# Start-up reordering in the graph and expert kernel: agg clearing, target computation, raw-group normalisation and the miss check

A Trainium2 kernel in raw Bass, reviewed for correctness before it was run.

## The reference

~~~python
import numpy as np
import jax
import jax.numpy as jnp
def _softmax(x, axis=-1):
    return jax.nn.softmax(x, axis=axis)
def _gelu(x):
    return jax.nn.gelu(x, approximate=True)
def _silu(x):
    return jax.nn.silu(x)
def _sigmoid(x):
    return jax.nn.sigmoid(x)
def _layernorm(x, axis=-1, eps=1e-05):
    m = jnp.mean(x, axis=axis, keepdims=True)
    v = jnp.var(x, axis=axis, keepdims=True)
    return (x - m) / jnp.sqrt(v + eps)
def _scatter_add(tgt, idx, src, axis=0):
    return tgt.at[idx].add(src)
def _segment_sum(src, seg, n):
    return jax.ops.segment_sum(src, seg, n)
kernel_name = 'mk_gnn_ffn_d1_gnn_r8_a15924'
def setup_inputs(seed: int=0):
    np.random.seed(seed)
    _w = jnp.asarray
    def _rec_inputs():
        import jax
        import jax.numpy as jnp
        _gk = jax.random.key(seed)
        x = -0.0003713 + 1 * jax.random.normal(jax.random.fold_in(_gk, 1), (6250, 256), jnp.float32)
        src = jax.random.randint(jax.random.fold_in(_gk, 2), (100000,), 0, 6250, jnp.int32)
        dst = jnp.minimum((6250 * jax.random.uniform(jax.random.fold_in(_gk, 3), (100000,)) ** 2.0).astype(jnp.int32), 49999)
        _o = jnp.argsort(dst, stable=True)
        src = src[_o]
        dst = dst[_o]
        return (x, src, dst)
    x, src, dst = _rec_inputs()
    def _L0_gnn_setup():
        import jax, jax.numpy as jnp
        import numpy as np
        N_NODES = 6250
        N_EDGES = 100000
        D_IN = 256
        D_OUT = 256
        key = jax.random.key(seed)
        k_feat, k_src, k_dst, k_ws, k_wn, k_b = jax.random.split(key, 6)
        feat = jax.random.normal(k_feat, (N_NODES, D_IN), dtype=jnp.float32)
        src = jax.random.randint(k_src, (N_EDGES,), 0, N_NODES)
        dst = jax.random.randint(k_dst, (N_EDGES,), 0, N_NODES)
        scale = 1.0 / np.sqrt(D_IN)
        W_self = jax.random.normal(k_ws, (D_IN, D_OUT), dtype=jnp.float32) * scale
        W_neigh = jax.random.normal(k_wn, (D_IN, D_OUT), dtype=jnp.float32) * scale
        b = jnp.zeros((D_OUT,), dtype=jnp.float32)
        return {'feat': feat, 'W_self': W_self, 'W_neigh': W_neigh, 'b': b, 'src': src, 'dst': dst}
    _L0_gnn_all = _L0_gnn_setup()
    _L0_gnn_in = {k: v for k, v in _L0_gnn_all.items() if k in ('W_self', 'W_neigh', 'b')}
    del _L0_gnn_all
    def _L0_ffn_setup():
        import jax, jax.numpy as jnp
        import numpy as np
        E = 8
        K = 2
        D = 256
        H = 512
        DOUT = 256
        EPS = 1e-05
        key = jax.random.key(seed)
        ks = jax.random.split(key, 9)
        s = 0.02
        return {'x': jax.random.normal(ks[0], (4, 1024, D), jnp.float32), 'gamma': 1.0 + 0.05 * jax.random.normal(ks[1], (D,), jnp.float32), 'beta': 0.05 * jax.random.normal(ks[2], (D,), jnp.float32), 'Wr': 0.01 * jax.random.normal(ks[3], (D, E), jnp.float32), 'br': jnp.zeros((E,), jnp.float32), 'W1': s * jax.random.normal(ks[4], (E, D, H), jnp.float32), 'b1': s * jax.random.normal(ks[5], (E, H), jnp.float32), 'W2': s * jax.random.normal(ks[6], (E, H, DOUT), jnp.float32), 'b2': s * jax.random.normal(ks[7], (E, DOUT), jnp.float32)}
    _L0_ffn_all = _L0_ffn_setup()
    _L0_ffn_in = {k: v for k, v in _L0_ffn_all.items() if k in ('gamma', 'beta', 'Wr', 'br', 'W1', 'b1', 'W2', 'b2')}
    del _L0_ffn_all
    return {'x': x, 'src': src, 'dst': dst, 'L0_gnn_W_self': _L0_gnn_in['W_self'], 'L0_gnn_W_neigh': _L0_gnn_in['W_neigh'], 'L0_gnn_b': _L0_gnn_in['b'], 'L0_ffn_gamma': _L0_ffn_in['gamma'], 'L0_ffn_beta': _L0_ffn_in['beta'], 'L0_ffn_Wr': _L0_ffn_in['Wr'], 'L0_ffn_br': _L0_ffn_in['br'], 'L0_ffn_W1': _L0_ffn_in['W1'], 'L0_ffn_b1': _L0_ffn_in['b1'], 'L0_ffn_W2': _L0_ffn_in['W2'], 'L0_ffn_b2': _L0_ffn_in['b2']}
def reference(x, src, dst, L0_gnn_W_self, L0_gnn_W_neigh, L0_gnn_b, L0_ffn_gamma, L0_ffn_beta, L0_ffn_Wr, L0_ffn_br, L0_ffn_W1, L0_ffn_b1, L0_ffn_W2, L0_ffn_b2):
    import jax
    import jax.numpy as jnp
    def _L0_gnn_ref(feat, W_self, W_neigh, b, src, dst):
        import jax, jax.numpy as jnp
        import numpy as np
        N_NODES = 6250
        N_EDGES = 100000
        D_IN = 256
        D_OUT = 256
        n = feat.shape[0]
        msg = feat[src]
        agg = jax.ops.segment_sum(msg, dst, num_segments=n)
        deg = jax.ops.segment_sum(jnp.ones_like(dst, dtype=feat.dtype), dst, num_segments=n)
        h_neigh = agg / jnp.maximum(deg, 1.0)[:, None]
        out = feat @ W_self + h_neigh @ W_neigh + b
        return out
    def _L0_ffn_ref(x, gamma, beta, Wr, br, W1, b1, W2, b2):
        import jax, jax.numpy as jnp
        import numpy as np
        E = 8
        K = 2
        D = 256
        H = 512
        DOUT = 256
        EPS = 1e-05
        mu = jnp.mean(x, axis=-1, keepdims=True)
        var = jnp.mean(jnp.square(x - mu), axis=-1, keepdims=True)
        xn = (x - mu) * jax.lax.rsqrt(var + EPS) * gamma + beta
        logits = jnp.einsum('bsd,de->bse', xn, Wr) + br
        top_vals, top_idx = jax.lax.top_k(logits, K)
        w = jax.nn.softmax(top_vals, axis=-1)
        w_full = jnp.einsum('bsk,bske->bse', w, jax.nn.one_hot(top_idx, E, dtype=w.dtype))
        y = jnp.zeros(x.shape[:-1] + (DOUT,), x.dtype)
        for e in range(E):
            h = jax.nn.gelu(jnp.einsum('bsd,dh->bsh', xn, W1[e]) + b1[e], approximate=False)
            y_e = jnp.einsum('bsh,hd->bsd', h, W2[e]) + b2[e]
            y = y + y_e * w_full[..., e, None]
        return y
    x = x + _L0_gnn_ref(_layernorm(x, axis=-1), L0_gnn_W_self, L0_gnn_W_neigh, L0_gnn_b, src, dst)
    x = x + _L0_ffn_ref(_layernorm(x, axis=-1)[None], L0_ffn_gamma, L0_ffn_beta, L0_ffn_Wr, L0_ffn_br, L0_ffn_W1, L0_ffn_b1, L0_ffn_W2, L0_ffn_b2)[0]
    return x
_drawn_inputs = setup_inputs
def setup_inputs(seed=0):
    import zlib
    import numpy as np
    out = dict(_drawn_inputs(seed))
    spreads = {'L0_gnn_b': (0.0, 0.1), 'L0_ffn_br': (0.0, 0.1)}
    factors = {'L0_ffn_gamma': 8.0, 'L0_ffn_beta': 6.89, 'L0_ffn_b1': 8.0, 'L0_ffn_b2': 6.081}
    for name, (base, spread) in spreads.items():
        noise = np.random.default_rng([zlib.crc32(name.encode()), seed]).standard_normal(out[name].shape)
        drawn = base * np.exp(spread * noise) if base else spread * noise
        out[name] = jnp.asarray(drawn.astype(out[name].dtype))
    for name, factor in factors.items():
        out[name] = (out[name] * factor).astype(out[name].dtype)
    return out
~~~

## The kernel before

This version passed the check below.

Parts that the change does not touch are left out, as marked.

~~~python
import math
from contextlib import ExitStack
import concourse.bass as bass
from concourse import mybir
P = 128
F32 = mybir.dt.float32
I32 = mybir.dt.int32
U32 = mybir.dt.uint32
ALU = mybir.AluOpType
ACT = mybir.ActivationFunctionType
AX = mybir.AxisListType
EPS = 1e-5
GT = 4
GS = 4
ROWS_AHEAD = 4
LC = 7
CHUNKS = (3, *[LC] * 6, 4)
AHEAD = 5
XF = 3
XP = 6
XR = 9
XW = 3
XY = 6
CONSTS = 16
EMPTY = 18
SHARE = 17 * P
RAW = 7
CLEARED = (8, 30)
DENSE_BLOCKS = (0, 3, 6, 9, 18, 47)
DENSE_GAP = (1.25, 2.3)
MERGE_CLAIMS = ((28, 12), (32, 16), (36, 20), (40, 24), (44, 28))
LAST_CLAIM = 40
MERGES_BESIDE = (3, 3, 3, 2, 2, 2, 2, 2)
TILES_BEHIND = 2
MERGE_BUFFERS = 15
MERGE_SEMS = 4
STAGE_BUFFERS = 3
FIRST_LIST = 8
LIST_STEP = 4
FINISH_GAP = (3.45, 3.18)
TILE_GAP = 1.75
BLOCK_STEPS = {"turn": (0, 0), "copy": (1, 0), "product": (2, 1), "x1": (3, 1), "root": (3, 1), "normal": (4, 2),
               "store": (4, 2), "second": (5, 2), "turn_normal": (5, 3), "copy_normal": (6, 3), "router": (7, 4),
               "choose": (8, 4), "shares": (8, 4), "place": (9, 5), "slots": (10, 5), "count": (11, 6), "list": (12, 6),
               "scatter": (13, 7)}
TILE_STEPS = {"turn": (0, 0), "copy": (1, 0), "hidden": (2, 1), "bias": (3, 1), "gelu": (3, 1), "result": (4, 2),
              "weigh": (5, 2), "store": (7, 4), "add": (9, 5)}
DENSE_STEPS = {"hidden": (0, 0), "bias": (1, 0), "gelu": (1, 0), "result": (2, 1), "sum": (3, 1)}
def plan(NB, NG, NE):
    done_at = []
    for n in range(NB - 1):
        g = int((NG * GT * P * math.sqrt((NB - 1 - n) / NB) - 1024) // (GT * P))
        done_at.append(NG - 1 - max(g, 0))
    done_at.append(NG - 1)
# ... lines 55 to 114 left out
def build(nc, x, src, dst, w_self, w_neigh, b_gnn, gamma, beta, w_r, b_r, w1, b1, w2, b2, out):
    NP, D = x.shape
    NB = NP // P
    NT = src.shape[1]
    NG = NT // GT
    DK = D // P
    NE, _, H = w1.shape
    HK = H // P
    R = D + 1
    NJ_ALL = (2 * NP + NE * (P - 1)) // P
    CAP = 3 * SHARE
    FILLS = NE * SHARE // (2 * P)
    first_of = [sum(CHUNKS[:c]) for c in range(len(CHUNKS) + 1)]
    LC_N = len(CHUNKS)
# ... lines 129 to 131 left out
    NJ = len(list_of)
    EARLY = NE * len(DENSE_BLOCKS)
    UNITS = EARLY + NJ
    STAGE_MERGES = len([at for n, tiles, at in merges if at is not None])
# ... lines 136 to 147 left out
    DENSE = max(block_at["router"][NB - 1], tile_at["hidden"][-1] + 1)
    END = max(tile_at["add"][-1] + 1, DENSE + NE + 1)
    table = nc.dram_tensor("feature_table", [NP, D], F32, kind="Internal").ap()
    expert_out = nc.dram_tensor("expert_out", [NE * CAP + EMPTY * P, D], F32, kind="Internal").ap()
    rows_tab = nc.dram_tensor("expert_rows", [NE * CAP + EMPTY * P, R], F32, kind="Internal").ap()
# ... lines 153 to 155 left out
    with ExitStack() as ctx:
        def sb(name, shape, dt=F32):
            return ctx.enter_context(nc.sbuf_tensor(name, shape, dt))
        def sem(name):
            return ctx.enter_context(nc.semaphore(name))
        bank = [ctx.enter_context(nc.psum_tensor(f"bank{i}", [P, 512], F32)) for i in range(8)]
# ... lines 162 to 344 left out
        LAST = NB - 1
# ... lines 346 to 378 left out
        def _(sp):
# ... lines 380 to 390 left out
            for c in range(LC_N):
                s = slice(first_of[c], first_of[c + 1])
                sp.wait_ge(feat_ready, first_of[c + 1])
                sp.dma_start(table_v[:, s, :], xs[:, s, :]).then_inc(table_out, 16)
            sp.wait_ge(consts, CONSTS)
            sp.dma_start(out[NP:NP + P, :], empty_row[:, 0:D]).then_inc(trash_out, 16)
            sp.wait_ge(table_out, 16 * LC_N)
            sp.dma_start(ws_sb[:, :, :], w_self.rearrange("(k p) n -> p k n", p=P)).then_inc(small_in, 16)
            sp.dma_start(wn_sb[:, :, :], w_neigh.rearrange("(k p) n -> p k n", p=P)).then_inc(small_in, 16)
            sp.dma_start(bg_sb[:, :], b_gnn.broadcast_to([P, D])).then_inc(small_in, 16)
            sp.dma_start(wr_sb[:, :, :], w_r.rearrange("(k p) n -> p k n", p=P)).then_inc(small_in, 16)
            sp.dma_start(br_sb[:, :], b_r.broadcast_to([P, NE])).then_inc(small_in, 16)
            sp.dma_start(gb_sb[:, 0, :], gamma).then_inc(small_in, 16)
            sp.dma_start(gb_sb[:, 1, :], beta).then_inc(small_in, 16)
# ... lines 405 to 419 left out
            def close_lists(S, n_lists):
                sp.wait_ge(S.listed, n_lists)
                for e0 in range(0, NE, 4):
                    ends = load_values(mybir.EngineType.SP, end_i[0:1, e0:e0 + 4], NE * CAP - P, **unchecked)
                    for end in ends:
                        sp.dma_start(rows_tab[bass.ds(end, P), :], empty_row[:, :]).then_inc(S.ends_out, 16)
                sp.wait_ge(S.ends_out, 16 * NE)
            def load_early_w1(u):
# ... lines 428 to 455 left out
            for t in range(END):
# ... lines 457 to 460 left out
                if t == 2 * HK + 1:
                    sp.wait_ge(summed, t)
                    sp.dma_start(b1_sb[:, :, :], b1).then_inc(w2_in, 16)
                    sp.dma_start(b2_sb[:, :, :], b2.broadcast_to([P, NE * D]).rearrange("p (e d) -> p e d", e=NE)).then_inc(w2_in, 16)
                if 2 * HK + 2 <= t < 2 * HK + 2 + EMPTY:
                    i = t - (2 * HK + 2)
                    sp.dma_start(rows_tab[NE * SHARE + i * P:NE * SHARE + (i + 1) * P, :], empty_row[:, :]).then_inc(trash_out, 16)
                for i in range(FILLS):
                    if t == 2 * HK + 2 + i // 2:
                        two = expert_out[2 * P * i:2 * P * (i + 1), :].rearrange("(p c) d -> p c d", c=2)
                        sp.dma_start(two, empty_row[:, 0:D].unsqueeze(1).broadcast_to([P, 2, D])).then_inc(trash_out, 16)
                for j in tiles_in(t, "store"):
                    store_rows(main, j)
# ... lines 474 to 501 left out
            sp.wait_ge(d_sum, 2 * (EARLY + NE))
            sp.dma_start(nodes(out, 0), agg[:, 0, 0:D]).then_inc(d_out, 16)
            for k in range(STAGE_BUFFERS):
                sp.wait_ge(x_in[k], 16 * (merge_buffer.count(k) + 1))
# ... lines 506 to 508 left out
            with sp.If(n_miss > 0):
                sp.dma_start(dst_i[:, :], dst).then_inc(dst_in, 16)
                sp.wait_ge(edges_done, 1)
                for i in range(EMPTY):
                    sp.dma_start(rows_tab[NE * CAP + i * P:NE * CAP + (i + 1) * P, :], empty_row[:, :]).then_inc(trash_out, 16)
                load_nodes(again, 0, 0)
                with sp.Fori(1, NB) as n:
# ... lines 516 to 534 left out
        def _(pool):
# ... lines 536 to 541 left out
            precise = {"allow_small_or_imprecise_dtypes": True}
            pool.memset(ones[:, :], 1.0).then_inc(consts, 1)
            pool.iota(iota[:, :], [[1, P]], base=0, channel_multiplier=0, **precise).then_inc(consts, 1)
            pool.iota(iota_p[:, :], [[0, 1]], base=0, channel_multiplier=1, **precise).then_inc(consts, 1)
            pool.iota(caps[:, :], [[SHARE, NE + 1]], base=0, channel_multiplier=0, **precise).then_inc(consts, 1)
            pool.iota(rows_128[:, :], [[P, P]], base=0, channel_multiplier=0, **precise).then_inc(consts, 1)
            pool.memset(half[:, :], 0.5).then_inc(consts, 1)
            pool.memset(signs[:, 0:1], 0.5).then_inc(consts, 1)
            pool.memset(signs[:, 1:2], -0.5).then_inc(consts, 1)
            pool.memset(eps_1[:, :], EPS).then_inc(consts, 1)
            pool.memset(eps_2[:, :], EPS * EPS).then_inc(consts, 1)
            pool.memset(empty_row[:, :], 0.0).then_inc(consts, 1)
            pool.memset(placed_so_far[:, :], 0.0).then_inc(consts, 1)
            pool.memset(handed[:, :], 0.0).then_inc(consts, 1)
            pool.memset(upto[:, :], 0.0).then_inc(consts, 1)
            pool.wait_ge(consts, 1)
            pool.affine_select(out=ident[:, :], in_=ones[:, :], compare_op=ALU.is_equal, fill=0.0,
                               base=0, pattern=[[-1, P]], channel_multiplier=1).then_inc(consts, 1)
            pool.affine_select(out=upper[:, :], in_=ones[:, :], compare_op=ALU.is_gt, fill=0.0,
                               base=0, pattern=[[1, P]], channel_multiplier=-1).then_inc(consts, 1)
            pool.memset(ring[:, :, D:D + 1], 1.0).then_inc(ring_ones, 1)
            for s in range(2 * (RAW - GS)):
                pool.memset(rows[s][:, :, D:D + 1], 1.0).then_inc(ring_ones, 1)
            pool.memset(agg[:, 0:CLEARED[0], :], 0.0).then_inc(agg_zero, 1)
            def gather(t):
                g, q = NG - 1 - t, t % GS
                if t >= RAW:
                    pool.wait_ge(summed, (t - ROWS_AHEAD if t - GS >= RAW else t - RAW) + 1)
                if t >= GS:
                    pool.wait_ge(gathered[q], 16 * GT * (t // GS))
                for i in range(GT):
                    k = g * GT + i
                    pool.indirect_dma_start(group_row(t, i)[:, 0:D], None, x if t < RAW else table,
                                            bass.IndirectOffsetOnAxis(src_sb[:, k:k + 1], 0)).then_inc(gathered[q], 16)
            def scatter_rows(S, n):
# ... lines 577 to 579 left out
                for c in range(2):
                    pool.indirect_dma_start(rows_tab, bass.IndirectOffsetOnAxis(slots_at(S, n)[:, c:c + 1], 0),
                                            rows[s][:, c, :], None).then_inc(S.scattered[s], 16)
            def take_rows(i):
                n, tiles, at = merges[i]
# ... lines 585 to 591 left out
                for c in range(2):
                    pool.indirect_dma_start(merge_b[k][:, c * D:(c + 1) * D], None, expert_out[0:NE * SHARE, :],
                                            bass.IndirectOffsetOnAxis(slots_at(main, n)[:, c:c + 1], 0)).then_inc(taken[i % MERGE_SEMS], 16)
            pool.wait_ge(src_in, 16)
# ... lines 596 to 610 left out
            with pool.If(n_miss > 0):
                pool.wait_ge(dst_in, 32)
                pool.memset(ring[:, 0, D:D + 1], 1.0).then_inc(ring_ones, 1)
                with pool.Fori(0, NT) as t:
# ... lines 615 to 617 left out
                    pool.sem_inc(gate_pool, 1)
                    pool.indirect_dma_start(ring[:, 0, 0:D], None, table,
                                            bass.IndirectOffsetOnAxis(idx[:, 0:1], 0)).then_inc(m_gathered, 16)
                scatter_rows(again, 0)
# ... lines 622 to 624 left out
                def take_again(n):
# ... lines 626 to 628 left out
                    for c in range(2):
                        pool.indirect_dma_start(again_b[:, c * D:(c + 1) * D], None, expert_out,
                                                bass.IndirectOffsetOnAxis(slot_2[:, c:c + 1], 0)).then_inc(m_gathered, 16)
                take_again(0)
                with pool.Fori(1, NB) as n:
                    take_again(n)
        @block.scalar
        def _(act):
            def hold(s, v):
                if isinstance(v, int) and v == 0:
                    return
                act.wait_ge(s, v)
                if not isinstance(v, int):
                    act.sem_inc(gate_act, 1)
            act.dma_start(dst_i[:, :], dst).then_inc(dst_in, 16)
            x_v = x.rearrange("(p b) d -> p b d", p=P)
            for c in range(1, LC_N, 2):
                s = slice(first_of[c], first_of[c + 1])
                act.dma_start(xs[:, s, :], x_v[:, s, :]).then_inc(x_in[c], 16)
            act.wait_ge(consts, CONSTS)
            lo, hi = CLEARED
            act.copy(agg[:, lo:hi, :], empty_row[:, :].unsqueeze(1).broadcast_to([P, hi - lo, R])).then_inc(agg_zero, 1)
            def root_of(c):
                lo, hi = first_of[c], first_of[c + 1]
                act.wait_ge(var_ready, c + 1)
                act.activation(rstd[:, lo:hi], mv[:, lo:hi, 1], ACT.Sqrt, bias=eps_1[:, 0:1]).then_inc(root_ready, 1)
            def raw_root_of(t):
                lo, hi = t * GT, (t + 1) * GT
                act.wait_ge(var_ready, LC_N + t + 1)
                act.activation(rstd[:, lo:hi], mv[:, lo:hi, 1], ACT.Sqrt, bias=eps_1[:, 0:1]).then_inc(root_ready, 1)
            def raw_normal(t):
                act.wait_ge(stats_ready, LC_N + t + 1)
                for i in range(t * GT, (t + 1) * GT):
                    r = group_row(t, i - t * GT)[:, 0:D]
                    last = act.activation(r, r, ACT.Identity, bias=nmr[:, i:i + 1], scale=rstd[:, i:i + 1])
                last.then_inc(feat_ready, 1)
            root_of(0)
            for c in range(LC_N):
                lo, hi = first_of[c], first_of[c + 1]
                act.wait_ge(stats_ready, c + 1)
                for b in range(lo, hi):
                    act.activation(xs[:, b, :], xs[:, b, :], ACT.Identity, bias=nmr[:, b:b + 1],
                                   scale=rstd[:, b:b + 1]).then_inc(feat_ready, 1)
                    if b == (lo + hi) // 2 and c + 1 < LC_N:
                        root_of(c + 1)
                if c == LC_N - 2:
                    raw_root_of(0)
                    raw_root_of(1)
            raw_normal(0)
            raw_normal(1)
            raw_root_of(2)
            raw_root_of(3)
            raw_normal(2)
            raw_normal(3)
            for t in range(4, RAW):
                raw_root_of(t)
                raw_normal(t)
            def copy_sums(S, n):
                hold(S.produced, S.freed(n, 2))
                hold(S.sums_turned, n + 1)
                act.copy(sums_t[S.slot(n, 2)][:, :, :], sums_b[:, :].rearrange("p (k t) -> p k t", k=2 * DK)).then_inc(S.sums_copied, 1)
            def root(S, n):
                s = S.slot(n, 2)
                hold(S.moments, n + 1)
                act.activation(nscale[s][:, :], nmv[s][:, 1:2], ACT.Sqrt, bias=eps_2[:, 0:1], scale=1.0 + EPS).then_inc(S.root, 1)
            def second_row(S, n):
                s = S.slot(S.nth(n), XP)
                hold(S.normal, n + 1)
                act.copy(rows[s][:, 1, 0:D], rows[s][:, 0, 0:D]).then_inc(S.second, 1)
            def copy_normal(S, n):
                hold(S.routed, S.freed(n, 2))
# ... lines 700 to 786 left out
        def _(pe):
# ... lines 788 to 793 left out
            pe.sem_inc(m_sum, 1)
            pe.wait_ge(consts, CONSTS)
            pe.wait_ge(base_ready, 1)
            pe.matmul(product_b[:, 0:NG], ones[0:1, :], base_f, start=True, stop=True).then_inc(base_bc, 1)
            pe.wait_ge(ring_ones, 1 + 2 * (RAW - GS))
            def turn(to, rows_of):
# ... lines 800 to 802 left out
            def group(t):
                q = t % GS
                pe.wait_ge(hot_ready, t + 1)
                if t < RAW:
                    pe.wait_ge(feat_ready, NB + t + 1)
                pe.wait_ge(gathered[q], 16 * GT * (t // GS + 1))
                if t >= 2:
                    pe.wait_ge(added, t - 1)
# ... lines 811 to 934 left out
            for t in range(END):
# ... lines 936 to 952 left out
                for e in dense_in(t):
                    dense_hidden(e)
                for e in dense_in(t - 1):
                    dense_result(e)
                for n in blocks_in(t, "turn_normal"):
                    turn_normal(main, n)
                for n in blocks_in(t, "product"):
                    product(main, n)
                for u in early_in(t, "result"):
                    if u == 0:
                        pe.wait_ge(w2_in, 16 * (HK + 2))
                    early_result(u)
                for j in tiles_in(t, "result"):
                    if j == 0:
                        pe.wait_ge(w2_in, 16 * (HK + 2))
                    results(main, j)
                if t < NG:
                    group(t)
                if t == 3:
                    pe.wait_ge(miss_sum, 1)
                    pe.matmul(small_b[0:1, 0:1], n_missed[:, 0:1], ones[:, 0:1], start=True, stop=True).then_inc(miss_bc, 1)
            pe.wait_ge(miss_ready, 1)
            n_miss = pe.value_load(missed_i[0:1, 0:1], min_val=0, max_val=2 * NT * P)
            with pe.If(n_miss > 0):
                pe.wait_ge(ring_ones, 2 + 2 * (RAW - GS))
                with pe.Fori(0, NT) as t:
                    pe.wait_ge(m_gathered, 16 * (t + 1))
                    pe.sem_inc(gate_pe, 1)
                    with pe.Fori(0, NB) as w:
                        pe.wait_ge(m_hot, NB * t + w + 1)
                        pe.wait_ge(m_add, NB * t + w + 2)
                        pe.matmul(bank[0][:, 0:D + 1], onehot[:, 0, 0, :], ring[:, 0, :],
                                  start=True, stop=True).then_inc(m_sum, 1)
                pe.wait_ge(edges_done, 1)
                def finish_again(n):
                    turn_sums(again, n, n)
                    product(again, n)
# ... lines 990 to 1005 left out
        def _(dve):
            def hold(s, v):
                if isinstance(v, int) and v == 0:
                    return
                dve.wait_ge(s, v)
                if not isinstance(v, int):
                    dve.sem_inc(gate_dve, 1)
            links = [0]
            def link(ins):
                links[0] += 1
                ins.then_inc(chain, 1)
                dve.wait_ge(chain, links[0])
            def linker(s, first, count):
                done = [0]
                def after(ins):
                    done[0] += 1
                    assert done[0] <= count
                    ins.then_inc(s, 1)
                    hold(s, first + done[0])
                return after
            dve.sem_inc(m_add, 1)
            dve.memset(agg[:, CLEARED[1]:NB + 1, :], 0.0).then_inc(agg_zero, 1)
            dve.wait_ge(dst_in, 16)
            dve.tensor_copy(base_f, dst_i[0:1, :].rearrange("p (g t) -> p g t", t=GT)[:, :, 0]).then_inc(base_ready, 1)
            dve.wait_ge(base_bc, 1)
            dve.wait_ge(consts, CONSTS)
            link(dve.tensor_copy(base_i[:, :], product_b[:, 0:NG]))
            by_group = inside[:, :].rearrange("p (g t) -> p g t", t=GT)
            link(dve.tensor_tensor(by_group, dst_i[:, :].rearrange("p (g t) -> p g t", t=GT),
                                   base_i[:, :].unsqueeze(2).broadcast_to([P, NG, GT]), ALU.subtract))
            dve.tensor_scalar(dst_i[:, :], dst_i[:, :], P - 1, None, ALU.bitwise_and)
            link(dve.tensor_scalar(target[:, :], inside[:, :], float(P), None, ALU.is_lt))
            link(dve.scalar_tensor_tensor(out=inside[:, :], in0=inside[:, :], scalar=0.0, in1=target[:, :],
                                          op0=ALU.is_ge, op1=ALU.mult))
            link(dve.scalar_tensor_tensor(out=target[:, :], in0=dst_i[:, :], scalar=1.0, in1=inside[:, :],
                                          op0=ALU.add, op1=ALU.mult))
            link(dve.tensor_scalar(target[:, :], target[:, :], -1.0, None, ALU.add))
            def moments_of(c):
                lo, hi = first_of[c], first_of[c + 1]
                dve.wait_ge(x_in[c], 16)
                for b in range(lo, hi):
                    last = dve.bn_stats(stats[:, b, :], xs[:, b, :])
                link(last)
                for b in range(lo, hi):
                    last = dve.bn_aggr(mv[:, b, :], stats[:, b, :])
                last.then_inc(var_ready, 1)
            def raw_moments(t):
                lo, hi = t * GT, (t + 1) * GT
                dve.wait_ge(feat_ready, hi)
                dve.wait_ge(gathered[t % GS], 16 * GT * (t // GS + 1))
                for i in range(lo, hi):
                    last = dve.bn_stats(stats[:, i, :], group_row(t, i - lo)[:, 0:D])
                link(last)
                for i in range(lo, hi):
                    last = dve.bn_aggr(mv[:, i, :], stats[:, i, :])
                last.then_inc(var_ready, 1)
            moments_of(0)
            for c in range(LC_N):
                lo, hi = first_of[c], first_of[c + 1]
                if c + 1 < LC_N:
                    moments_of(c + 1)
                else:
                    raw_moments(0)
                    raw_moments(1)
                dve.wait_ge(root_ready, c + 1)
                link(dve.reciprocal(rstd[:, lo:hi], rstd[:, lo:hi]))
                dve.scalar_tensor_tensor(out=nmr[:, lo:hi], in0=mv[:, lo:hi, 0], scalar=-1.0, in1=rstd[:, lo:hi],
                                         op0=ALU.mult, op1=ALU.mult).then_inc(stats_ready, 1)
            def raw_scales(t):
                lo, hi = t * GT, (t + 1) * GT
                dve.wait_ge(root_ready, LC_N + t + 1)
                link(dve.reciprocal(rstd[:, lo:hi], rstd[:, lo:hi]))
                dve.scalar_tensor_tensor(out=nmr[:, lo:hi], in0=mv[:, lo:hi, 0], scalar=-1.0, in1=rstd[:, lo:hi],
                                         op0=ALU.mult, op1=ALU.mult).then_inc(stats_ready, 1)
            def one_hots(t):
                g, q = NG - 1 - t, t % GS
                if t >= GS:
                    dve.wait_ge(summed, t - GS + 1)
                dve.tensor_tensor(onehot[:, q, :, :], iota[:, :].unsqueeze(1).broadcast_to([P, GT, P]),
                                  target[:, g * GT:(g + 1) * GT].unsqueeze(2).broadcast_to([P, GT, P]),
                                  ALU.is_equal).then_inc(hot_ready, 1)
            raw_scales(0)
            raw_scales(1)
            one_hots(0)
            one_hots(1)
            down = reach[:, :, :].rearrange("o j e -> o (j e)")[:, 0:NG]
            dve.memset(down, 0.0)
            link(dve.tensor_scalar(block_i[:, :], base_i[0:1, :], 7, None, ALU.arith_shift_right))
            link(dve.tensor_tensor(down[:, 1:NG], base_i[0:1, 1:NG], base_i[0:1, 0:NG - 1], ALU.is_lt))
            link(dve.tensor_scalar(base_i[:, :], base_i[:, :], P - 1, None, ALU.bitwise_and))
            link(dve.tensor_scalar(in_second[:, :], base_i[:, :], iota_p[:, 0:1], None, ALU.is_gt))
            link(dve.tensor_scalar(in_first[:, :], in_second[:, :], -1.0, 1.0, ALU.mult, ALU.add))
            dve.wait_ge(agg_zero, 3)
            def claims():
                link(dve.tensor_scalar(inside[:, :], inside[:, :], -1.0, 1.0, ALU.mult, ALU.add))
                link(dve.tensor_reduce(n_missed[:, 0:1], inside[:, :], AX.X, ALU.add))
                link(dve.tensor_reduce(fine[:, 0:1], down, AX.X, ALU.add))
                link(dve.tensor_tensor(n_missed[0:1, 0:1], n_missed[0:1, 0:1], fine[:, 0:1], ALU.add))
                for n in range(NB - 1):
                    f, g = NB - 1 - n, NG - 1 - done_at[n]
                    last = dve.tensor_copy(claim[:, f - 1:f], block_i[:, g:g + 1])
                link(last)
                link(dve.tensor_tensor(claim[:, :], claim[:, :], iota[0:1, 1:NB], ALU.is_ge))
                link(dve.tensor_reduce(fine[:, 1:2], claim[:, :], AX.X, ALU.add))
                dve.tensor_tensor(n_missed[0:1, 0:1], n_missed[0:1, 0:1], fine[:, 1:2], ALU.add).then_inc(miss_sum, 1)
            def add_sums(t, blk):
                g = NG - 1 - t
                dve.wait_ge(summed, t + 1)
                if t:
                    dve.wait_ge(added, t)
                for n, mask in ((0, in_first), (1, in_second)):
                    a = agg[:, bass.ds(blk + n, 1), :].rearrange("p o d -> p (o d)")
                    last = dve.scalar_tensor_tensor(out=a, in0=bank[t % 2][:, 0:D + 1], scalar=mask[:, g:g + 1],
                                                    in1=a, op0=ALU.mult, op1=ALU.add)
                last.then_inc(added, 1)
            def degrees(S, n, b):
# ... lines 1122 to 1125 left out
                else:
                    dve.tensor_copy(sums_again, agg[:, bass.ds(b, 1), 0:D].rearrange("p o d -> p (o d)")).then_inc(S.sums_set, 1)
                after(dve.tensor_scalar(ninv[s][:, :], agg[:, bass.ds(b, 1), D], 1.0, None, ALU.max))
                after(dve.reciprocal(ninv[s][:, :], ninv[s][:, :]))
                x0 = xf[S.slot(n, XF)][:, :]
# ... lines 1131 to 1134 left out
            def x1_sums(S, n):
                s, s2 = S.slot(n, XF), S.slot(n, 2)
                after = linker(S.c_sum, 2 * n, 2)
                hold(S.produced, n + 1)
                after(dve.scalar_tensor_tensor(out=xf[s][:, :], in0=product_b[:, D:2 * D], scalar=ninv[s2][:, 0:1], in1=xf[s][:, :],
                                               op0=ALU.mult, op1=ALU.add))
                x1 = x1_of(S, n)
                dve.tensor_tensor(x1, xf[s][:, :], product_b[:, 0:D], ALU.add).then_inc(S.x1_set, 1)
                hold(S.x1_set, n + 1)
                after(dve.bn_stats(nstats[s2][:, :], x1))
                dve.bn_aggr(nmv[s2][:, :], nstats[s2][:, :]).then_inc(S.moments, 1)
            def normal(S, n):
# ... lines 1147 to 1149 left out
                hold(S.root, n + 1)
                after(dve.reciprocal(nscale[s2][:, :], nscale[s2][:, :]))
                hold(S.scattered[p], 32 * (S.use(S.nth(n), XP) - 1))
                if S.planned and n == 0:
                    dve.wait_ge(summed, RAW)
                if S.planned and n - 1 in DENSE_BLOCKS:
                    hold(S.normal_turned, n)
                dve.tensor_scalar(rows[p][:, 0, 0:D], x1, nmv[s2][:, 0:1], nscale[s2][:, 0:1],
                                  ALU.subtract, ALU.mult).then_inc(S.normal, 1)
            def choose(S, n):
                s = S.slot(n, 2)
# ... lines 1161 to 1165 left out
                after(dve.max(top[s][:, :], logits[s][:, :]))
                dve.tensor_tensor(lead[s][:, :], top[s][:, 0:1], top[s][:, 1:2], ALU.subtract).then_inc(S.lead_set, 1)
                after(dve.max_index(top_i[s][:, :], top[s][:, :], logits[s][:, :]))
                after(dve.tensor_copy(top_f[s][:, :], top_i[s][:, 0:2]))
# ... lines 1170 to 1172 left out
            def slots(S, n, b):
# ... lines 1174 to 1185 left out
                dve.scalar_tensor_tensor(out=rows[s][:, :, D], in0=signs[:, :], scalar=share[s2][:, 0:1], in1=half[:, :],
                                         op0=ALU.mult, op1=ALU.add).then_inc(S.rows_set, 1)
            def hand_out(S, c, first, upto_n, whole):
                k = upto_n - first
# ... lines 1190 to 1228 left out
                after(dve.scalar_tensor_tensor(out=list_f[:, 1, 0:k], in0=rows_128[:, 0:k], scalar=tile_0[:, 0:1], in1=list_f[:, 1, 0:k],
                                               op0=ALU.add, op1=ALU.add))
                dve.tensor_scalar(list_i[:, first:upto_n, 1], list_f[:, 1, 0:k], float(NE * CAP + (EMPTY - 1) * P), None, ALU.min).then_inc(S.listed, 1)
            def merge_claim(k):
                link(dve.scalar_tensor_tensor(out=fresh[:, :], in0=handed[:, :], scalar=float(P), in1=snap[:, k, :],
# ... lines 1234 to 1260 left out
            def weighted(S, j, e):
# ... lines 1262 to 1265 left out
                after(dve.tensor_tensor(y[:, :], result_b[:, 0:D], b2_sb[:, bass.ds(e, 1), :].rearrange("p o d -> p (o d)"),
                                        ALU.add))
                dve.tensor_scalar(y[:, :], y[:, :], row[S.slot(j, XR)][:, D:D + 1], None, ALU.mult).then_inc(S.y_set, 1)
            dense_hidden_b, dense_result_b = (hidden_b, bank[0]), (result_b, bank[1])
            def dense_shares(n, first):
# ... lines 1271 to 1274 left out
                after(dve.scalar_tensor_tensor(out=two_shares[:, :], in0=signs[:, :], scalar=share[s][:, 0:1], in1=half[:, :],
                                               op0=ALU.mult, op1=ALU.add))
                after(dve.tensor_scalar(spread[0][:, :], choice[s][:, 0, :], two_shares[:, 0:1], None, ALU.mult))
                after(dve.scalar_tensor_tensor(out=spread[1][:, :], in0=choice[s][:, 1, :], scalar=two_shares[:, 1:2],
                                               in1=spread[0][:, :], op0=ALU.mult, op1=ALU.add))
            def early_sum(u):
                y, e = x1_of(main, DENSE_BLOCKS[u // NE]), u % NE
                if u:
                    dve.wait_ge(d_sum, 2 * u)
                dve.scalar_tensor_tensor(out=y, in0=b2_sb[:, e, :], scalar=spread[1][:, e:e + 1], in1=y,
                                         op0=ALU.mult, op1=ALU.add).then_inc(d_sum, 1)
                dve.wait_ge(d_sum, 2 * u + 1)
                dve.wait_ge(main.result, unit_of_dense[u] + 1)
                dve.scalar_tensor_tensor(out=y, in0=result_b[:, 0:D], scalar=spread[1][:, e:e + 1], in1=y,
                                         op0=ALU.mult, op1=ALU.add).then_inc(d_sum, 1)
            def dense_bias(e):
                if e == 0:
# ... lines 1292 to 1295 left out
                dve.tensor_tensor(hid[e % 2], dense_hidden_b[e % 2][:, :].rearrange("p (k t) -> p k t", k=HK),
                                  b1_sb[:, e, :].unsqueeze(2).broadcast_to([P, HK, P]), ALU.add).then_inc(d_biased, 1)
            def dense_sum(e):
                y = x1_of(main, LAST)
                dve.wait_ge(d_sum, 2 * (EARLY + e))
                dve.scalar_tensor_tensor(out=y, in0=b2_sb[:, e, :], scalar=spread[1][:, e:e + 1], in1=y,
                                         op0=ALU.mult, op1=ALU.add).then_inc(d_sum, 1)
                dve.wait_ge(d_sum, 2 * (EARLY + e) + 1)
                dve.wait_ge(d_result, e + 1)
                dve.scalar_tensor_tensor(out=y, in0=dense_result_b[e % 2][:, 0:D], scalar=spread[1][:, e:e + 1], in1=y,
                                         op0=ALU.mult, op1=ALU.add).then_inc(d_sum, 1)
            def group_sums(t):
                hold(main.sums_turned, len([n for n in range(LAST) if block_at["turn"][n] <= t]))
                beside = [u for u in range(EARLY) if DENSE_BLOCKS[u // NE] == LAST - 1 and dense_at["sum"][u] <= t]
                if beside:
                    dve.wait_ge(d_sum, 2 * (beside[-1] + 1))
                add_sums(t - 1, window_of.pop(t - 1))
            of_tile, window_of = {}, {}
            for t in range(END):
                if t == NG:
                    group_sums(t)
                if t < NG:
                    if t % GS == 0:
                        g = NG - 1 - t
                        windows = load_values(mybir.EngineType.DVE, block_i[0:1, g - GS + 1:g + 1], NB - 1, **unchecked)
                        for i in range(GS):
                            window_of[t + i] = windows[GS - 1 - i]
                    if t + 2 < RAW:
                        raw_moments(t + 2)
                    if t + 2 < NG:
                        one_hots(t + 2)
                    if t + 2 < RAW:
                        raw_scales(t + 2)
                if t == 3:
                    claims()
                if t == 5:
                    dve.wait_ge(miss_bc, 1)
                    link(dve.tensor_copy(n_missed[0:1, 1:2], small_b[0:1, 0:1]))
                for n in blocks_in(t, "normal"):
                    normal(main, n)
                for u in early_in(t, "bias"):
                    if u == 0:
                        dve.wait_ge(w2_in, 16 * (HK + 2))
                    hidden_bias(main, unit_of_dense[u], u % NE)
                for j in tiles_in(t, "bias"):
                    if j == 0:
                        dve.wait_ge(w2_in, 16 * (HK + 2))
                    dve.wait_ge(main.listed, list_of[j] + 1)
                    of_tile[j] = expert(j)
                    hidden_bias(main, main.unit(j), of_tile[j])
                for n in blocks_in(t, "list"):
                    if n in list_at:
                        c = list_at[n]
                        hand_out(main, c, lists[c - 1][1] if c else 0, lists[c][1], c == len(lists) - 1)
# ... lines 1350 to 1384 left out
            with dve.If(n_miss > 0):
                dve.wait_ge(dst_in, 32)
                dve.tensor_copy(target[:, :], dst_i[:, :])
                for b in range(NB):
                    last = dve.memset(agg[:, b, :], 0.0)
                last.then_inc(m_add, 1)
                dve.wait_ge(m_add, 2)
                with dve.Fori(0, NT) as t:
                    with dve.Fori(0, NB) as w:
                        dve.wait_ge(m_sum, NB * t + w + 1)
                        dve.tensor_scalar(onehot[:, 0, 0, :], iota[:, :], target[:, bass.ds(t, 1)], None,
                                          ALU.is_equal).then_inc(m_hot, 1)
                        dve.wait_ge(m_hot, NB * t + w + 1)
# ... lines 1398 to 1433 left out
def kernel(x, src, dst, L0_gnn_W_self, L0_gnn_W_neigh, L0_gnn_b, L0_ffn_gamma, L0_ffn_beta, L0_ffn_Wr, L0_ffn_br,
# ... lines 1435 to 1457 left out
    for name, a in arrays.items():
        a = np.ascontiguousarray(a)
        feeds[f"in_{name}"] = a
        args[name] = nc.dram_tensor(f"in_{name}", a.shape, mybir.dt.from_np(a.dtype), kind="ExternalInput").ap()
    out = nc.dram_tensor("out", (n_pad + P, d), F32, kind="ExternalOutput").ap()
# ... lines 1463 to 1466 left out
~~~

## The change

The change shortens the path from launch to the first edge group. ACT loads its Sqrt table with a throwaway activation and clears `agg` in two smaller copies placed around `root_of(0)`. DVE starts on feature moments at once. It computes edge offsets and one-hot targets later, in pieces that fill its waits on ACT, and the second raw group's moments, root and scales move behind the first group's. The miss tally and its matmul move from step 3 to step `CLAIMS` = 9, out of the busy opening steps.

~~~diff
--- before.py
+++ after.py
@@ -24,9 +24,10 @@
 CONSTS = 16
 EMPTY = 18
 SHARE = 17 * P
 RAW = 7
-CLEARED = (8, 30)
+CLAIMS = 9
+CLEARED = (8, 20, 32)
 DENSE_BLOCKS = (0, 3, 6, 9, 18, 47)
 DENSE_GAP = (1.25, 2.3)
 MERGE_CLAIMS = ((28, 12), (32, 16), (36, 20), (40, 24), (44, 28))
 LAST_CLAIM = 40
@@ -645,10 +646,11 @@
             for c in range(1, LC_N, 2):
                 s = slice(first_of[c], first_of[c + 1])
                 act.dma_start(xs[:, s, :], x_v[:, s, :]).then_inc(x_in[c], 16)
             act.wait_ge(consts, CONSTS)
-            lo, hi = CLEARED
-            act.copy(agg[:, lo:hi, :], empty_row[:, :].unsqueeze(1).broadcast_to([P, hi - lo, R])).then_inc(agg_zero, 1)
+            act.activation(nscale[0][:, :], eps_2[:, 0:1], ACT.Sqrt)
+            def clear(lo, hi):
+                act.copy(agg[:, lo:hi, :], empty_row[:, :].unsqueeze(1).broadcast_to([P, hi - lo, R])).then_inc(agg_zero, 1)
             def root_of(c):
                 lo, hi = first_of[c], first_of[c + 1]
                 act.wait_ge(var_ready, c + 1)
                 act.activation(rstd[:, lo:hi], mv[:, lo:hi, 1], ACT.Sqrt, bias=eps_1[:, 0:1]).then_inc(root_ready, 1)
@@ -661,9 +663,11 @@
                 for i in range(t * GT, (t + 1) * GT):
                     r = group_row(t, i - t * GT)[:, 0:D]
                     last = act.activation(r, r, ACT.Identity, bias=nmr[:, i:i + 1], scale=rstd[:, i:i + 1])
                 last.then_inc(feat_ready, 1)
+            clear(CLEARED[0], CLEARED[1])
             root_of(0)
+            clear(CLEARED[1], CLEARED[2])
             for c in range(LC_N):
                 lo, hi = first_of[c], first_of[c + 1]
                 act.wait_ge(stats_ready, c + 1)
                 for b in range(lo, hi):
@@ -672,10 +676,10 @@
                     if b == (lo + hi) // 2 and c + 1 < LC_N:
                         root_of(c + 1)
                 if c == LC_N - 2:
                     raw_root_of(0)
-                    raw_root_of(1)
             raw_normal(0)
+            raw_root_of(1)
             raw_normal(1)
             raw_root_of(2)
             raw_root_of(3)
             raw_normal(2)
@@ -967,9 +971,9 @@
                         pe.wait_ge(w2_in, 16 * (HK + 2))
                     results(main, j)
                 if t < NG:
                     group(t)
-                if t == 3:
+                if t == CLAIMS:
                     pe.wait_ge(miss_sum, 1)
                     pe.matmul(small_b[0:1, 0:1], n_missed[:, 0:1], ones[:, 0:1], start=True, stop=True).then_inc(miss_bc, 1)
             pe.wait_ge(miss_ready, 1)
             n_miss = pe.value_load(missed_i[0:1, 0:1], min_val=0, max_val=2 * NT * P)
@@ -1023,24 +1027,11 @@
                     ins.then_inc(s, 1)
                     hold(s, first + done[0])
                 return after
             dve.sem_inc(m_add, 1)
-            dve.memset(agg[:, CLEARED[1]:NB + 1, :], 0.0).then_inc(agg_zero, 1)
+            dve.memset(agg[:, CLEARED[2]:NB + 1, :], 0.0).then_inc(agg_zero, 1)
             dve.wait_ge(dst_in, 16)
             dve.tensor_copy(base_f, dst_i[0:1, :].rearrange("p (g t) -> p g t", t=GT)[:, :, 0]).then_inc(base_ready, 1)
-            dve.wait_ge(base_bc, 1)
-            dve.wait_ge(consts, CONSTS)
-            link(dve.tensor_copy(base_i[:, :], product_b[:, 0:NG]))
-            by_group = inside[:, :].rearrange("p (g t) -> p g t", t=GT)
-            link(dve.tensor_tensor(by_group, dst_i[:, :].rearrange("p (g t) -> p g t", t=GT),
-                                   base_i[:, :].unsqueeze(2).broadcast_to([P, NG, GT]), ALU.subtract))
-            dve.tensor_scalar(dst_i[:, :], dst_i[:, :], P - 1, None, ALU.bitwise_and)
-            link(dve.tensor_scalar(target[:, :], inside[:, :], float(P), None, ALU.is_lt))
-            link(dve.scalar_tensor_tensor(out=inside[:, :], in0=inside[:, :], scalar=0.0, in1=target[:, :],
-                                          op0=ALU.is_ge, op1=ALU.mult))
-            link(dve.scalar_tensor_tensor(out=target[:, :], in0=dst_i[:, :], scalar=1.0, in1=inside[:, :],
-                                          op0=ALU.add, op1=ALU.mult))
-            link(dve.tensor_scalar(target[:, :], target[:, :], -1.0, None, ALU.add))
             def moments_of(c):
                 lo, hi = first_of[c], first_of[c + 1]
                 dve.wait_ge(x_in[c], 16)
                 for b in range(lo, hi):
@@ -1058,16 +1049,32 @@
                 link(last)
                 for i in range(lo, hi):
                     last = dve.bn_aggr(mv[:, i, :], stats[:, i, :])
                 last.then_inc(var_ready, 1)
+            def base_offsets():
+                dve.wait_ge(base_bc, 1)
+                dve.wait_ge(consts, CONSTS)
+                link(dve.tensor_copy(base_i[:, :], product_b[:, 0:NG]))
+                by_group = inside[:, :].rearrange("p (g t) -> p g t", t=GT)
+                link(dve.tensor_tensor(by_group, dst_i[:, :].rearrange("p (g t) -> p g t", t=GT),
+                                       base_i[:, :].unsqueeze(2).broadcast_to([P, NG, GT]), ALU.subtract))
+            def low_bits():
+                dve.tensor_scalar(dst_i[:, :], dst_i[:, :], P - 1, None, ALU.bitwise_and)
+                link(dve.tensor_scalar(target[:, :], inside[:, :], float(P), None, ALU.is_lt))
+            def targets():
+                link(dve.scalar_tensor_tensor(out=inside[:, :], in0=inside[:, :], scalar=0.0, in1=target[:, :],
+                                              op0=ALU.is_ge, op1=ALU.mult))
+                link(dve.scalar_tensor_tensor(out=target[:, :], in0=dst_i[:, :], scalar=1.0, in1=inside[:, :],
+                                              op0=ALU.add, op1=ALU.mult))
+                link(dve.tensor_scalar(target[:, :], target[:, :], -1.0, None, ALU.add))
             moments_of(0)
             for c in range(LC_N):
                 lo, hi = first_of[c], first_of[c + 1]
                 if c + 1 < LC_N:
                     moments_of(c + 1)
                 else:
                     raw_moments(0)
-                    raw_moments(1)
+                    base_offsets()
                 dve.wait_ge(root_ready, c + 1)
                 link(dve.reciprocal(rstd[:, lo:hi], rstd[:, lo:hi]))
                 dve.scalar_tensor_tensor(out=nmr[:, lo:hi], in0=mv[:, lo:hi, 0], scalar=-1.0, in1=rstd[:, lo:hi],
                                          op0=ALU.mult, op1=ALU.mult).then_inc(stats_ready, 1)
@@ -1083,20 +1090,23 @@
                     dve.wait_ge(summed, t - GS + 1)
                 dve.tensor_tensor(onehot[:, q, :, :], iota[:, :].unsqueeze(1).broadcast_to([P, GT, P]),
                                   target[:, g * GT:(g + 1) * GT].unsqueeze(2).broadcast_to([P, GT, P]),
                                   ALU.is_equal).then_inc(hot_ready, 1)
+            low_bits()
             raw_scales(0)
+            targets()
+            one_hots(0)
+            raw_moments(1)
+            one_hots(1)
             raw_scales(1)
-            one_hots(0)
-            one_hots(1)
             down = reach[:, :, :].rearrange("o j e -> o (j e)")[:, 0:NG]
             dve.memset(down, 0.0)
             link(dve.tensor_scalar(block_i[:, :], base_i[0:1, :], 7, None, ALU.arith_shift_right))
             link(dve.tensor_tensor(down[:, 1:NG], base_i[0:1, 1:NG], base_i[0:1, 0:NG - 1], ALU.is_lt))
             link(dve.tensor_scalar(base_i[:, :], base_i[:, :], P - 1, None, ALU.bitwise_and))
             link(dve.tensor_scalar(in_second[:, :], base_i[:, :], iota_p[:, 0:1], None, ALU.is_gt))
             link(dve.tensor_scalar(in_first[:, :], in_second[:, :], -1.0, 1.0, ALU.mult, ALU.add))
-            dve.wait_ge(agg_zero, 3)
+            dve.wait_ge(agg_zero, 4)
             def claims():
                 link(dve.tensor_scalar(inside[:, :], inside[:, :], -1.0, 1.0, ALU.mult, ALU.add))
                 link(dve.tensor_reduce(n_missed[:, 0:1], inside[:, :], AX.X, ALU.add))
                 link(dve.tensor_reduce(fine[:, 0:1], down, AX.X, ALU.add))
@@ -1325,11 +1335,11 @@
                     if t + 2 < NG:
                         one_hots(t + 2)
                     if t + 2 < RAW:
                         raw_scales(t + 2)
-                if t == 3:
+                if t == CLAIMS:
                     claims()
-                if t == 5:
+                if t == CLAIMS + 2:
                     dve.wait_ge(miss_bc, 1)
                     link(dve.tensor_copy(n_missed[0:1, 1:2], small_b[0:1, 0:1]))
                 for n in blocks_in(t, "normal"):
                     normal(main, n)
~~~

## The check

The check is the build for the chip, then a run in the instruction-level simulator with its race detector on. The run must end, and the outputs must be finite and agree with the reference within bounds. The ways it can end:

A. it passes
B. a data race: two accesses to the same memory (SBUF, PSUM or DRAM) that nothing orders, a PSUM bank conflict among them
C. a semaphore race: a wait that different increments can meet, or an increment or clear that is not ordered with a wait and can change what the wait sees
D. deadlock or hang: instructions wait on each other for ever, whether the build finds the cycle, the simulator stops, or the run times out
E. NaN or inf turns up in an output or on the way
F. wrong values: finite, but they differ from the reference by more than the check allows
G. a read of memory that was never written or still holds another tile's data, or an access out of bounds
H. the build refuses the kernel: no space, an operand or instruction that the hardware rules do not allow, or a check of the builder such as low-precision accumulation
I. the chip stops the program with an error

## The review, before the run

Sizes used: NB = 49 and LC_N = 8, since the chunks sum to 49. NT is about 784, so NG is about 196.

**`small_b` (least trusted).** PE now writes `small_b[0:1, 0:1]` at the end of t = 9, and DVE reads it at t = 11 instead of t = 5. No wait shown makes PE's later writes of this bank wait for that read directly.
- For n = 0, `plan` gives g = floor((100352·0.98974 − 1024)/512) = 191, so `done_at` = 4.
- `add_sums(4)` runs in `group_sums(5)`. `group_sums(t)` first holds `sums_turned` for every turn at or before t, so a turn at t = 5 would wait on itself. The first turn is therefore at t = 6 or later.
- `"router": (7, 4)` puts the first router at t = 13 or later.
- PE's `group(12)` has by then waited for `added` ≥ 11. That comes from `group_sums(11)`, which follows the linked read in DVE's program at t = 11.
- The order holds for a write of this bank from the router step on. It assumes that no earlier block step uses this bank; the bank's other uses are in omitted code.

**`base_f` and `product_b`.** DVE used to wait on `base_bc` before any moments. Now `moments_of` runs while PE may still be reading `base_f`.
- `base_f` is a bare access pattern, probably a view of another tensor. A view of `stats` would be a race. A view of `target`, `inside` or `reach` would not, because those are written only after the `base_bc` wait.
- `product_b` is safe. DVE's copy is linked before `hot_ready`, and PE's `group(0)` needs `hot_ready`.

**Root and statistics semaphores.**
- `var_ready`, `root_ready` and `stats_ready` each have one producer, still in the order chunks 0..7, raw 0, raw 1, raw 2.
- ACT's `raw_root_of(0)` needs `var_ready` 9, from `raw_moments(0)`. That precedes DVE's wait for `root_ready` 8, which `root_of(7)` has already given.
- `raw_normal(0)` needs `stats_ready` 9, from `raw_scales(0)`.
- `raw_root_of(1)` needs `var_ready` 10. DVE's `raw_moments(1)` asks only for `feat_ready` 8 and `gathered[1]` 64.
- `raw_scales(1)` then waits for `root_ready` 10. No cycle.

**Reuse of mv, rstd, nmr.** `raw_moments(1)` keeps `dve.wait_ge(feat_ready, hi)` with hi = 8, so ACT has finished with blocks 4 to 7 before they are overwritten.

**Targets.**
- `base_offsets` links `inside`. `low_bits` then overwrites `dst_i` and links `target`; in-order completion covers `dst_i` too.
- `targets` links its final write before `one_hots(0)`.
- `base_i` is shifted and masked only afterwards.

**`agg` clearing.** The ranges 0:8, 8:20, 20:32 and 32:50 tile the buffer. The increments are Pool 1, ACT 2 and DVE 1, and the wait is `agg_zero` ≥ 4, so every clear must finish before the first `add_sums`.

**Throwaway Sqrt.**
- `eps_2` is ready after the `consts` wait (14 plus 2 increments = 16), and sqrt(1e-10) is finite.
- `nscale[0]` is rewritten by `root`, much later on ACT. The `root_ready` to `stats_ready` round trip orders the two writes, and DVE reads it only after `S.root`.

**Late claims.**
- `inside`, `down` (inside `reach`) and `block_i` must survive to t = 9.
- The first `hand_out`, which could reuse `reach`, is for block 8: `done_at` = 20, so its list step is at t = 34 or later.
- PE waits for `miss_sum` after `group(9)`. DVE reaches `claims` at t = 9 after `one_hots(11)`, which needs only `summed` 8. DVE waits for `miss_bc` at t = 11. No cycle.
- `n_miss` is loaded after the loops, behind `miss_ready`.

**Numerics and shapes.** Formulas and dtypes are unchanged, and outside the `agg` clears so are operand shapes. The throwaway's `[P,1]` output matches the shape `root` writes.

What remains is a hidden alias of `base_f` or `inside`, or an unseen early use of the `small_b` bank.

Chances: A 0.80, B 0.11, C 0.02, D 0.03, E 0.005, F 0.02, G 0.005, H 0.01, I 0.00.

Forecast: A

## The result

The version passed the check. It also gave the right result on a Trainium2 chip.

## Which parts matter

Each of these was run through the same check:

- the change without its part at lines 649 to 666 (from `lo, hi = CLEARED`) of the kernel before: was refused by the build ("ValueError: too many values to unpack (expected 2) /   line 1470, in kernel: build(nc, out=out, **args) /   line 636, in build: @block.scalar")
- the change without its part at lines 1098 to 1331 (from `dve.wait_ge(agg_zero, 3)`) of the kernel before: deadlocked ("DeadlockException: Deadlock detected! / simulate(): machine quiescent with 17 timeline(s) still parked — deadlock: /   core 0 I-17351: parked on SemWait { wait: SyncWait { sync_type: semaphore, id: 124, ant_name: Some("miss_bc"), wait_mode: sem_ge_imm, wait_value: Some(1), wait_reg: None }, receive_overhead_ns: 7 }")

## Why

The change moves work to other places in the DVE, PE and ACT programs, and two blocks of the clearing from DVE to ACT, without changing any formula. It holds because every moved producer still comes before its waiter, and every count that changed was changed on both sides.

**Miss tally.** Three places moved together: DVE's `claims()` and PE's matmul to `CLAIMS` = 9, and DVE's `dve.wait_ge(miss_bc, 1)` to step 11.
- PE reaches its matmul after `group(9)`. That group needs `hot_ready` 10, which `one_hots(9)` gives on DVE at t = 7. It also needs `added` 8.
- `miss_sum` comes from DVE's `claims()` at t = 9.
- DVE waits for the answer only at t = 11, after everything that `group(9)` and the matmul, as printed, ask of DVE.

The second run with a part left out shows this decides. There DVE had `claims()` back at t = 3 and the wait back at t = 5, while PE kept step 9. In code order:
- The waiter is DVE at t = 5. By then it has issued one-hots up to `one_hots(7)`, so `hot_ready` stops at 8.
- The holder of `miss_bc` is PE's matmul at the end of t = 9, which lies behind `group(8)`.
- `group(8)` asks for `hot_ready` 9, from `one_hots(8)`, which DVE issues at t = 6, after the place where it is parked.

PE therefore cannot pass `group(8)`; it may park earlier, which the part of the message shown does not say. Each engine waits for the other, and the tool message names `miss_bc`.

**Clearing `agg`.** The clears cover 0:8 (Pool), 8:20 and 20:32 (ACT) and 32:50 (DVE), with one increment each, so `dve.wait_ge(agg_zero, 4)` means that all have finished. A wait of 3 could pass with one range still uncleared. The same left-out run also had 3 there, but it stopped on `miss_bc`, so that slip alone is not run. With the old ACT lines put back, `lo, hi = CLEARED` meets a tuple of three and the build refuses it; that shows only that the constant and its reader belong together.

**Second raw group.**
- DVE does `raw_moments(1)`, then `one_hots(1)`, then `raw_scales(1)`.
- ACT's `raw_root_of(1)` waits for `var_ready` 10, which `raw_moments(1)` gives.
- `raw_scales(1)` waits for `root_ready` 10, which `raw_root_of(1)` gives.

With `raw_scales(1)` placed before `raw_moments(1)`, DVE would wait for a root that waits for its own later moments (not run). `dve.wait_ge(feat_ready, hi)` with hi = 8 puts the overwriting of `mv` entries 4 to 7 after ACT has normalised blocks 0 to 7.

**Targets.** `base_offsets()` reads `dst_i` into `inside` under `link` before `low_bits()` masks `dst_i`. The last write of `target` is linked before `one_hots(0)`. Masking `dst_i` ahead of the subtraction would give wrong offsets (not run).

**Throwaway Sqrt.** It reads `eps_2` after `act.wait_ge(consts, CONSTS)`. The Pool lines give 14 plus 2 increments, which is 16. `root` rewrites `nscale[0]` later on the same engine.

**Not settled.** The storage behind `base_f` and the other uses of the `small_b` bank lie in lines left out. The pass with the race detector on and the right result on a chip are the only evidence shown for them. Nothing shown says whether the `n_miss > 0` branch ran, or how much time the change saves.

## On a chip

The version also gave the right result on a Trainium2 chip, so the reordering held there as well as in the simulator. One point a chip run tests is same-engine order on DVE: the Trainium skill's VectorE page (DVE Perf Modes) says that a read after a write on that engine is not safe merely because the pipeline drains, and the moved DVE code rests on `link`, or on a wait for another engine's semaphore, for it. Nothing shown gives timings, or says how often the chip run was repeated.

## The review in hindsight

The forecast was right. The step that decided it was the count in "Late claims": `one_hots(11)` needs only `summed` 8, PE's matmul comes after `group(9)`, and DVE waits for `miss_bc` at t = 11, so "No cycle". The deadlock in the run with the DVE part left out confirms that this is where the steps must agree. The `agg_zero` tally of Pool 1, ACT 2 and DVE 1 against 4 was also counted correctly.

No step of the review is shown wrong; its weakness is one of emphasis. The review gave the most distrust to reuse of `small_b`, through a long argument about the router. It gave the `miss_bc` handshake a few short sentences and did not say that, once `t == CLAIMS` on PE is step 9, DVE's wait for `miss_bc` must move to a later step too. The router argument also depends on block positions and bank uses in lines left out; the review did say so for the bank.

## What to carry to other kernels

When a handshake is moved to another step of unrolled per-engine loops, list every site on every engine that names the old step. Then count whether the signalling engine can reach its step using only what the waiting engine issued before it parked; a wait left at an earlier step deadlocked here. When one clear is split in two and each part increments the semaphore, check that every wait meant to cover all the clears counts the extra increment, and that the ranges still cover the buffer.
